# A change to a kernel

A Trainium2 kernel in raw Bass for eight cores. Each change is traced through the code before it is run; then its result is given, and at the end why.

## The inputs

From the reference program:

~~~python
kernel_name = 'mk_recurrent_d1_jaxref_2048_9c1908'
def setup_inputs(seed: int = 0):
    np.random.seed(seed)
    _w = jnp.asarray
    def _L0_attn_setup():
        import jax, jax.numpy as jnp
        import numpy as np
        B, T, FEATS, HEAD = (2, 2048, 2048, 16)
        DIM_HEAD = FEATS // HEAD
        EPS = float(jnp.finfo(jnp.float32).eps)
        def _rms_norm(u, g):
            return u * jax.lax.rsqrt(jnp.mean(u * u, axis=-1, keepdims=True) + EPS) * g
        key = jax.random.key(seed)
        kx, kw = jax.random.split(key)
        x = jax.random.normal(kx, (B, T, FEATS), dtype=jnp.float32)
        W = jax.random.normal(kw, (FEATS, FEATS), dtype=jnp.float32) / np.sqrt(FEATS)
        g1 = jnp.ones((DIM_HEAD,), dtype=jnp.float32)
        g2 = jnp.ones((DIM_HEAD,), dtype=jnp.float32)
        g3 = jnp.ones((DIM_HEAD,), dtype=jnp.float32)
        return {'x': x, 'W': W, 'g1': g1, 'g2': g2, 'g3': g3}
    _L0_attn_in = _L0_attn_setup()
    def _L0_ffn_setup():
        import jax, jax.numpy as jnp
        import numpy as np
        HIDDEN = 2048
        INTER = 8192
        B, S = (4, 1024)
        def _qmatmul(x, w_int8, scale):
            y = jnp.einsum('bsh,ho->bso', x, w_int8.astype(x.dtype))
            return y * scale
        key = jax.random.key(seed)
        ks = jax.random.split(key, 7)
        x = jax.random.normal(ks[0], (B, S, HIDDEN), dtype=jnp.float32)
        w_gate = jax.random.randint(ks[1], (HIDDEN, INTER), -128, 128, dtype=jnp.int32).astype(jnp.int8)
        w_up = jax.random.randint(ks[2], (HIDDEN, INTER), -128, 128, dtype=jnp.int32).astype(jnp.int8)
        w_down = jax.random.randint(ks[3], (INTER, HIDDEN), -128, 128, dtype=jnp.int32).astype(jnp.int8)
        s_gate = jax.random.uniform(ks[4], (INTER,), dtype=jnp.float32) * 0.02 + 0.001
        s_up = jax.random.uniform(ks[5], (INTER,), dtype=jnp.float32) * 0.02 + 0.001
        s_down = jax.random.uniform(ks[6], (HIDDEN,), dtype=jnp.float32) * 0.02 + 0.001
        return {'x': x, 'w_gate': w_gate, 'w_up': w_up, 'w_down': w_down, 's_gate': s_gate, 's_up': s_up, 's_down': s_down}
    _L0_ffn_in = _L0_ffn_setup()
    _d = {
        "L0_attn_x": _L0_attn_in["x"],
        "L0_attn_W": _L0_attn_in["W"],
        "L0_attn_g1": _L0_attn_in["g1"],
        "L0_attn_g2": _L0_attn_in["g2"],
        "L0_attn_g3": _L0_attn_in["g3"],
        "L0_ffn_w_gate": _L0_ffn_in["w_gate"],
        "L0_ffn_w_up": _L0_ffn_in["w_up"],
        "L0_ffn_w_down": _L0_ffn_in["w_down"],
        "L0_ffn_s_gate": _L0_ffn_in["s_gate"],
        "L0_ffn_s_up": _L0_ffn_in["s_up"],
        "L0_ffn_s_down": _L0_ffn_in["s_down"],
    }
    _x0 = _d["L0_attn_x"]
    _d["L0_attn_x"] = jax.random.normal(jax.random.fold_in(jax.random.key(seed), 1), (4, 2048, 2048), dtype=_x0.dtype)
    del _x0
    return _d
~~~

## The kernel

This version passes the check below. Parts that the changes do not touch are left out, as marked.

~~~python
import numpy as np
import ml_dtypes
import concourse.bass as bass
import concourse.mybir as mybir
from concourse.bass_utils import run_bass_kernel_spmd
from contextlib import ExitStack
F32 = mybir.dt.float32
BF16 = mybir.dt.bfloat16
I8 = mybir.dt.int8
AF = mybir.ActivationFunctionType
AX = mybir.AxisListType
ALU = mybir.AluOpType
KB = 1024
NTB = 16
NH = 16
NT = 2048
NC = 2048
ITOT = 8192
SEMAPHORES = (
    "ident_in", "small_in", "consts_set", "gq_set",
    "x_in0", "x_in1", "x_in2", "x_in3", "x_hi0", "x_hi1", "x_hi2", "x_hi3", "xT_in0", "xT_in1",
    "first_in0", "first_in1", "first_in2", "first_gate", "first_up", "first_tanh", "first_gated", "first_fused",
    "ln_part", "ln_mean", "ln_set", "ln_rstd", "xn_half", "xn_set", "xn_turned", "xnT_set", "xnT_copied",
    "w_done", "w_sq", "w_red", "w_rs", "rn_set",
    "shift_max", "shift_set",
    "rnT_in0", "rnT_in1", "rnTq_set", "att_done", "exp_done",
    "cs_done", "cs_kept", "cs_copied", "s_all", "rs_set", "sel_set", "f_high", "f_set", "f_turned", "frow_set", "f_spread", "fbc_set", "z_set", "y_done", "y_set",
    "early_gate", "early_up", "early_tanh", "early_gated", "early_fused",
    "s_done", "s_staged", "s_out0", "s_out1",
    "sd_in", "gu_done", "silu_set", "fuse_set",
    "dn_group", "dn_done", "dn_scaled", "dn_silu", "dn_gated", "dn_out",
)
def build():
    nc = bass.Bass("TRN2", target_bir_lowering=False)
    x_in = nc.dram_tensor("x_in", [NT, NC], F32, kind="ExternalInput")
    wt_in = nc.dram_tensor("wt_in", [NC, NC], F32, kind="ExternalInput")
    ws_in = nc.dram_tensor("ws_in", [NC, NC], F32, kind="ExternalInput")
    g1_in = nc.dram_tensor("g1_in", [128, 1], F32, kind="ExternalInput")
    g2_in = nc.dram_tensor("g2_in", [128, 1], F32, kind="ExternalInput")
    g3_in = nc.dram_tensor("g3_in", [128, 1], F32, kind="ExternalInput")
    wgu_in = nc.dram_tensor("wgu_in", [64, 128, 2, 16, 128], I8, kind="ExternalInput")
    wd_in = nc.dram_tensor("wd_in", [64, 128, 4, 512], I8, kind="ExternalInput")
    sg_in = nc.dram_tensor("sg_in", [128, 64], F32, kind="ExternalInput")
    su_in = nc.dram_tensor("su_in", [128, 64], F32, kind="ExternalInput")
    sd_in = nc.dram_tensor("sd_in", [1, NC], F32, kind="ExternalInput")
    id_in = nc.dram_tensor("id_in", [128, 128], BF16, kind="ExternalInput")
    out_hbm = nc.dram_tensor("out", [1024, NC], F32, kind="ExternalOutput")
    s_dram = nc.dram_tensor("s_dram", [1024, NC], BF16, kind="Internal")
    base = (nc.sbuf_base + 31) & ~31
    def sb(name, shape, dtype, off):
        return nc.alloc_sbuf_tensor_at(name, shape, dtype, offset=base + off)
    xnT_lo = sb("xnT_lo", [128, 16, 1024], BF16, 0)
    rn = sb("rn", [128, 16, 2048], BF16, 32 * KB)
    whT = sb("whT", [128, 16, 2048], BF16, 96 * KB)
    E = sb("E", [128, 24, 1024], BF16, 96 * KB)
    fuse_a = sb("fuse_a", [128, 4, 1024], BF16, 192 * KB)
    fuse_b = sb("fuse_b", [128, 2, 1024], BF16, 202 * KB + 864)
    XS = sb("XS", [128, 2560], BF16, 202 * KB + 864)
    fuse_c = sb("fuse_c", [128, 2, 1024], BF16, 156 * KB)
    fuse_d = sb("fuse_d", [128, 56, 1024], BF16, 32 * KB)
    fuse_e = sb("fuse_e", [128, 1024], BF16, 150 * KB)
    wgu_first = [sb(f"wgu_first{i}", [128, 2, 16, 128], BF16, o * KB)
                 for i, o in enumerate((80, 88, 72))]
    wgu = [sb(f"wgu{i}", [128, 2, 16, 128], BF16, 160 * KB + i * 8 * KB) for i in range(4)]
    wdb = [sb(f"wdb{i}", [128, 4, 512], BF16, 160 * KB + i * 4 * KB) for i in range(8)]
    silu_t = [sb(f"silu_t{i}", [128, 512], F32, 144 * KB + 2 * KB * i) for i in range(2)]
    sd_bc = sb("sd_bc", [128, 2048], F32, 0)
    xr_t = [sb(f"xr_t{i}", [128, 512], F32, 8 * KB + i * 2 * KB) for i in range(4)]
    s_sb = [sb(f"s_sb{i}", [128, 512], BF16, 16 * KB + i * KB) for i in range(4)]
    dsc = [sb(f"dsc{i}", [128, 512], F32, 20 * KB + i * 2 * KB) for i in range(2)]
    dsl = [sb(f"dsl{i}", [128, 512], F32, 24 * KB + i * 2 * KB) for i in range(2)]
    outs_t = [sb(f"outs_t{i}", [128, 512], F32, o * KB) for i, o in enumerate((28, 30, 144, 146))]
    x_t = [sb(f"x_t{i}", [128, 2048], F32, o)
           for i, o in enumerate((160 * KB, 168 * KB, 192 * KB, 32 * KB))]
    xn_t = [sb(f"xn_t{i}", [128, 2048], BF16, 176 * KB + i * 4 * KB) for i in range(2)]
    xnT_t = [sb(f"xnT_t{i}", [128, 16, 128], BF16, 184 * KB + i * 4 * KB) for i in range(2)]
    rnT = [sb(f"rnT{i}", [128, 16, 128], BF16, 160 * KB + i * 4 * KB) for i in range(2)]
    rnTq = [sb(f"rnTq{i}", [128, 16, 128], BF16, 168 * KB + i * 4 * KB) for i in range(2)]
    f_bc = sb("f_bc", [128, 1024], F32, 144 * KB)
    sel = sb("sel", [16, 8, 128], BF16, 148 * KB)
    early_e = sb("early_e", [128, 512], F32, 152 * KB)
    early_g = sb("early_g", [128, 512], F32, 154 * KB)
    ws = [sb(f"ws{i}", [128, 2048], BF16, o * KB) for i, o in enumerate(
        (160, 164, 168, 172, 128, 132, 136, 140, 104))]
    w_sq = [sb(f"w_sq{i}", [128, 512], F32, 203 * KB + i * 2 * KB) for i in range(2)]
    s_stage = [sb(f"s_stage{i}", [128, 2048], BF16, 96 * KB + i * 4 * KB) for i in range(2)]
    sml = 200 * KB
    gv = sb("gv", [128, 4], F32, sml + 64)
    ln_part = [sb(f"ln_part{i}", [128, 4, 6], F32, sml + 640 + 128 * i) for i in range(2)]
    ln_mv = [sb(f"ln_mv{i}", [128, 2], F32, sml + 96 + 32 * i) for i in range(2)]
    ln_sb = [sb(f"ln_sb{i}", [128, 2], F32, sml + 160 + 448 * i) for i in range(2)]
    S1 = [sb(f"S1_{i}", [128, 16], F32, sml + 192 + 64 * i) for i in range(2)]
    S2 = [sb(f"S2_{i}", [128, 16], F32, sml + 320 + 64 * i) for i in range(2)]
    Sc = sb("Sc", [128, 16], F32, sml + 448)
    rS = [sb(f"rS{i}", [128, 16], F32, sml + o) for i, o in enumerate((512, 2432))]
    f_hl = sb("f_hl", [128, 16], BF16, sml + 2304)
    shift = sb("shift", [128, 2], F32, sml + 576)
    ones_c = sb("ones_c", [128, 1], BF16, sml)
    eps = sb("eps", [128, 2], F32, sml + 32)
    rmsS = [sb(f"rmsS{i}", [128, 4], F32, sml + 896 + 32 * i) for i in range(2)]
    rsv = [sb(f"rsv{i}", [128, 8], F32, sml + 960 + 32 * i) for i in range(2)]
    sgv = sb("sgv", [128, 64], F32, sml + 1024)
    suv = sb("suv", [128, 64], F32, sml + 1280)
    ident = sb("ident", [128, 128], BF16, sml + 1536)
    gr1 = sb("gr1", [128, 128], F32, sml + 1792)
    hsg = sb("hsg", [128, 16], F32, sml + 2816)
    hgu = sb("hgu", [128, 16], F32, sml + 2560)
    frow = sb("frow", [16, 128], BF16, sml + 1792)
    gr2 = sb("gr2", [128, 128], F32, sml + 2304)
    with ExitStack() as ctx:
        PS = ctx.enter_context(nc.psum_tensor("PS", [128, 4096], F32))
        sem = {n: ctx.enter_context(nc.semaphore(n)) for n in SEMAPHORES}
        x_ld = [sem["x_in0"], sem["x_in1"], sem["x_in2"], sem["x_in3"]]
        x_hi = [sem["x_hi0"], sem["x_hi1"], sem["x_hi2"], sem["x_hi3"]]
        xT_ld = [sem["xT_in0"], sem["xT_in1"]]
        wt_ld = [ctx.enter_context(nc.semaphore(f"wt_in{i}")) for i in range(8)]
        ws_ld = [ctx.enter_context(nc.semaphore(f"ws_in{i}")) for i in range(16)]
        wgu_ld = [ctx.enter_context(nc.semaphore(f"wgu_in{i}")) for i in range(4)]
        wd_ld = [ctx.enter_context(nc.semaphore(f"wd_in{i}")) for i in range(8)]
        xr_ld = [ctx.enter_context(nc.semaphore(f"xr_in{i}")) for i in range(4)]
        sb_ld = [ctx.enter_context(nc.semaphore(f"sb_in{i}")) for i in range(4)]
        o_st = [ctx.enter_context(nc.semaphore(f"out_st{i}")) for i in range(4)]
        rnT_ld = [sem["rnT_in0"], sem["rnT_in1"]]
        s_st = [sem["s_out0"], sem["s_out1"]]
        block = ctx.enter_context(nc.Block())
        UNITS = ([(tb, q) for q in range(4) for tb in range(4)]
                 + [(tb, q) for tb in range(4, 14) for q in range(4)]
                 + [(14, 0), (14, 1), (15, 0), (15, 1), (14, 2), (14, 3), (15, 2), (15, 3)])
        def unit_bank(i):
            return 512 * ((i + 2) % 6)
        def x_place(tb):
            return tb if tb < 4 else tb % 2
        def x_landed(tb):
            return 16 if tb < 4 else 16 * ((tb - 4) // 2 + 2)
        def last_unit(tb):
            return max(i for i, (tile, q) in enumerate(UNITS) if tile == tb)
        def turn_bank(tb, grp):
            return (2 + 4 * (tb == 1) + grp) % 8
        SLOTS = 24
        def row_block(row):
            return (row + 8) % 16
        def slot_of(s):
            if s < 16:
                return 8 + s // 2, 8 * (s % 2)
            return s - 16, 0
        def column_blocks(s):
            rb, first = slot_of(s)
            if not first:
                return (0, 4)
            return (12, 8) if rb < 12 else (12,)
        def e_slot(h, row):
            return (16 * h + row) % 24
        def first_bank(b, up):
            return 512 * ((6, 0, 4)[b] + up)
        EARLY = 19
        Y_SLOT = (8, 9, 10, 11, 12, 13, 14, 15, 16, 17, 19, 20, 22, 23)
        FILL = (1, 1, 3, 1, 3, 3, 3, 3, 2, 2, 2, 2, 1, 1, 1, 1, 1, 1, 0, 0, 0, 0, 0, 0)
        FILL_0 = (8,) * 2 + (3, 3, 2) * 4 + (2,) * 4 + (1,) * 4 + (2,) * 2
        SUMS = {17: (8, 9, 10, 11), 18: (0, 1), 19: (2,), 20: (3, 4), 21: (5,), 22: (6, 7)}
        def unit_in(h):
            return h + 1
        def U(e):
            return (1, 3, 5)[e] if e < 3 else e + 3
        LATE = EARLY + 3
        def wgu_place(blk):
            return 2 + blk % 2 if blk < 11 else blk % 4
        def wgu_loads(blk):
            return sum(wgu_place(b) == wgu_place(blk) for b in range(blk + 1))
        def fuse_at(blk):
            if blk < 4:
                return fuse_a[:, blk, :]
            if blk < 6:
                return fuse_c[:, blk - 4, :]
            if blk == 10:
                return fuse_e[:, :]
            if blk == 63:
                return fuse_b[:, 0, :]
            return fuse_d[:, {6: 5, 7: 7, 8: 1, 9: 3, 11: 0, 12: 2, 13: 4, 14: 6}.get(blk, blk - 7), :]
        def early_bank(e):
            return 512 * {0: 6, 17: 0}.get(e, 4)
        def late_bank(u):
            return 1024 * ((u - LATE) % 4)
        def down_bank(rt):
            return 512 * ((rt + 4) % 8)
        WS_ORDER = tuple(range(2, 15)) + (1, 15, 0)
        def ws_half(fc, half):
            if fc == 1:
                return fuse_b[:, half, :]
            if 2 <= fc < 7 or fc == 15:
                return rn[:, 2 * min(fc, 7) + half, 1024:2048]
            return ws[fc - 7 if fc else 8][:, 1024 * half:1024 * (half + 1)]
        @block.tensor
        def pe(t):
            t.wait_ge(sem["ident_in"], 16)
            def turn_xn(tb, grp):
# ... lines 196 to 202 left out
                for kk in range(4):
                    k = grp * 4 + kk
                    mm = t.matmul(
                        PS[:, ofs + kk * 128:ofs + (kk + 1) * 128],
                        xn_t[tb % 2][:, 128 * k:128 * (k + 1)], ident[:, :],
                        start=True, stop=True)
                mm.then_inc(sem["xn_turned"], 1)
# ... lines 210 to 276 left out
            def y_matmul(h, m):
                row, n = divmod(m, 2)
                if n == 0:
                    t.wait_ge(sem["z_set"], 16 * h + row + 1)
                if m == 0:
                    t.wait_ge(sem["fbc_set"], h + 1)
                mm = t.matmul(PS[:, 3072 + 512 * n:3584 + 512 * n],
                              rn[:, h, 128 * row_block(row):128 * (row_block(row) + 1)],
                              E[:, e_slot(h, row), 512 * n:512 * (n + 1)],
                              start=(row == 0), stop=(row == 15))
                if m == 31:
                    mm.then_inc(sem["y_done"], 1)
            def early_matmul(e, m):
# ... lines 290 to 304 left out
                elif m == 16:
                    if 2 <= e <= 16:
                        t.wait_ge(sem["frow_set"], e - 1)
                    elif e == 18:
                        t.wait_ge(sem["frow_set"], NH)
                mm = t.matmul(PS[:, pofs:pofs + 512], wgu[wgu_place(blk)][:, up, k, :],
                              xnT_lo[:, k, 512 * half:512 * (half + 1)],
                              start=(k == 0), stop=(k == 15))
# ... lines 313 to 316 left out
            def y_row(h, row):
                for n in range(2):
                    y_matmul(h, 2 * row + n)
            def turn_f(h):
                t.wait_ge(sem["f_set"], h + 1)
                t.wait_ge(sem["early_fused"], h + 2)
                t.matmul(PS[0:16, 2560:2688], f_hl[:, :], ident[:, :],
                         start=True, stop=True).then_inc(sem["f_turned"], 1)
            def spread_f(h):
                t.wait_ge(sem["frow_set"], h + 1)
                if h >= 1:
                    t.wait_ge(sem["y_set"], h)
                else:
                    t.wait_ge(sem["sel_set"], 1)
                for jb in range(8):
                    mm = t.matmul(PS[:, 3072 + 128 * jb:3072 + 128 * (jb + 1)], sel[:, jb, :],
                                  frow[:, :], start=True, stop=True)
                mm.then_inc(sem["f_spread"], 1)
            t.wait_ge(sem["consts_set"], 3)
            for h in range(NH):
                t.wait_ge(sem["rnTq_set"], h + 1)
                fill = 0
                for s in range(SLOTS):
# ... lines 340 to 343 left out
                    rb = slot_of(s)[0]
                    for n, cb in enumerate(column_blocks(s)):
                        mm = t.matmul(
                            PS[:, 1024 * (s % 2) + 512 * n:1024 * (s % 2) + 512 * (n + 1)],
# ... lines 348 to 368 left out
                    for jb in SUMS.get(s, ()):
# ... lines 370 to 372 left out
                        else:
                            parts = [XS[:, 512 * row + 128 * (jb - 8):512 * row + 128 * (jb - 7)]
                                     for row in range(4)]
                        for i, part in enumerate(parts):
                            mm = t.matmul(PS[:, 2048 + jb:2049 + jb], part, ones_c[:, :],
                                          start=(i == 0), stop=(i == len(parts) - 1))
# ... lines 379 to 412 left out
                        mm = t.matmul(
                            PS[:, pofs + 512 * n:pofs + 512 * (n + 1)],
                            lhsT, ws_half(fc, n // 2)[:, 512 * (n % 2):512 * (n % 2 + 1)],
                            start=(fc == WS_ORDER[0]), stop=(fc == 0))
                    if fc == 0:
                        mm.then_inc(sem["s_done"], 1)
            for u in range(LATE, 128):
                blk, half = divmod(u, 2)
                pg = late_bank(u)
                w = wgu[wgu_place(blk)]
                if half == 0:
                    t.wait_ge(wgu_ld[wgu_place(blk)], 16 * wgu_loads(blk))
                if u == LATE:
                    t.wait_ge(sem["s_staged"], 7)
                elif u == LATE + 2:
                    t.wait_ge(sem["s_staged"], 8)
                elif u >= LATE + 4:
                    t.wait_ge(sem["fuse_set"], u - LATE - 3)
                for k in range(16):
                    t.matmul(PS[:, pg:pg + 512], w[:, 0, k, :],
                             xnT_lo[:, k, 512 * half:512 * (half + 1)],
                             start=(k == 0), stop=(k == 15))
                for k in range(16):
                    mm = t.matmul(PS[:, pg + 512:pg + 1024], w[:, 1, k, :],
                                  xnT_lo[:, k, 512 * half:512 * (half + 1)],
                                  start=(k == 0), stop=(k == 15))
                mm.then_inc(sem["gu_done"], 1)
            for oc in range(4):
                for q in range(12):
                    grp = 16 * oc + q
                    t.wait_ge(wd_ld[grp % 8], 16 * (grp // 8 + 1))
                    for rt in range(8):
                        if grp == 0:
                            t.wait_ge(sem["fuse_set"], 125 - LATE + rt // 2)
                        elif q == 0:
                            t.wait_ge(sem["dn_scaled"], 8 * (oc - 1) + rt + 1)
                        for u in range(4):
                            mm = t.matmul(PS[:, down_bank(rt):down_bank(rt) + 512],
                                          fuse_at(4 * q + u)[:, 128 * rt:128 * (rt + 1)],
                                          wdb[grp % 8][:, u, :],
                                          start=(q == 0 and u == 0), stop=False)
                        if rt == 7:
                            mm.then_inc(sem["dn_group"], 1)
                for rt in range(8):
                    for q in range(12, 16):
                        grp = 16 * oc + q
                        if rt == 0:
                            t.wait_ge(wd_ld[grp % 8], 16 * (grp // 8 + 1))
                            if grp == 15:
                                t.wait_ge(sem["fuse_set"], 128 - LATE)
                        for u in range(4):
                            mm = t.matmul(PS[:, down_bank(rt):down_bank(rt) + 512],
                                          fuse_at(4 * q + u)[:, 128 * rt:128 * (rt + 1)],
                                          wdb[grp % 8][:, u, :],
                                          start=False, stop=(q == 15 and u == 3))
                        if q == 15:
                            mm.then_inc(sem["dn_done"], 1)
                        elif rt == 7:
                            mm.then_inc(sem["dn_group"], 1)
        @block.vector
        def dve(v):
            def gains():
                v.wait_ge(sem["small_in"], 112)
                v.tensor_mul(gv[:, 2:3], gv[:, 0:1], gv[:, 1:2]).then_inc(sem["gq_set"], 1)
                v.wait_ge(sem["gq_set"], 1)
                v.tensor_scalar_mul(gv[:, 2:3], gv[:, 2:3], 0.08838834764831843).then_inc(sem["gq_set"], 1)
                v.tensor_mul(gr1[:, :], gr1[:, :], gr2[:, :]).then_inc(sem["shift_max"], 1)
                v.wait_ge(sem["shift_max"], 1)
                v.tensor_scalar_mul(gr2[:, :], gr1[:, :], -1.0).then_inc(sem["shift_max"], 1)
                v.wait_ge(sem["shift_max"], 2)
                v.tensor_tensor(gr1[:, :], gr1[:, :], gr2[:, :], ALU.max).then_inc(sem["shift_max"], 1)
                v.wait_ge(sem["shift_max"], 3)
                v.reduce_max(shift[:, 0:1], gr1[:, :], axis=AX.X).then_inc(sem["shift_max"], 1)
                v.wait_ge(sem["shift_max"], 4)
                v.tensor_scalar(shift[:, 0:1], shift[:, 0:1], -(128.0 ** 0.5), 64.0,
                                ALU.mult, ALU.add).then_inc(sem["shift_set"], 1)
                v.wait_ge(sem["shift_set"], 1)
                v.tensor_scalar_min(shift[:, 1:2], shift[:, 0:1], 0.0).then_inc(sem["shift_set"], 1)
                v.tensor_scalar_mul(hsg[:, :], sgv[:, 0:16], 0.5).then_inc(sem["gq_set"], 1)
                v.wait_ge(sem["gq_set"], 3)
                v.tensor_mul(hgu[:, :], hsg[:, :], suv[:, 0:16]).then_inc(sem["gq_set"], 1)
            def stats(tb):
                for c in range(4):
                    if c == 0:
                        v.wait_ge(x_ld[x_place(tb)], x_landed(tb))
                    elif tb < 4 and c == 2:
                        v.wait_ge(x_hi[tb], 16)
                    v.bn_stats(ln_part[tb % 2][:, c, :],
                               x_t[x_place(tb)][:, 512 * c:512 * (c + 1)]).then_inc(sem["ln_part"], 1)
                v.wait_ge(sem["ln_part"], 4 * tb + 4)
                if tb >= 2:
                    v.wait_ge(sem["xn_set"], tb - 1)
                v.bn_aggr(ln_mv[tb % 2][:, :], ln_part[tb % 2][:, :, :]).then_inc(sem["ln_mean"], 1)
                v.wait_ge(sem["ln_mean"], tb + 1)
                v.tensor_scalar_mul(ln_mv[tb % 2][:, 0:1], ln_mv[tb % 2][:, 0:1],
                                    -1.0).then_inc(sem["ln_set"], 1)
            def copy_xnT(tb, grp):
                ofs = 512 * turn_bank(tb, grp)
                v.wait_ge(sem["xn_turned"], 4 * tb + grp + 1)
                v.tensor_copy(xnT_lo[:, 4 * grp:4 * (grp + 1), 128 * tb:128 * (tb + 1)],
                              PS[:, ofs:ofs + 512]).then_inc(sem["xnT_set"], 1)
            def first_gate(b):
                ofs = first_bank(b, 0)
                v.wait_ge(sem["first_tanh"], b + 1)
                if b:
                    v.wait_ge(sem["first_fused"], b)
                v.scalar_tensor_tensor(
                    w_sq[1][:, :], w_sq[0][:, :], 1.0, PS[:, ofs:ofs + 512],
                    ALU.add, ALU.mult).then_inc(sem["first_gated"], 1)
            def first_product(b):
                ofs = first_bank(b, 1)
                v.wait_ge(sem["first_gated"], b + 1)
                v.wait_ge(sem["first_up"], b + 1)
                v.scalar_tensor_tensor(
                    fuse_at(b)[:, 0:512], PS[:, ofs:ofs + 512],
                    hgu[:, b:b + 1], w_sq[1][:, :],
                    ALU.mult, ALU.mult).then_inc(sem["first_fused"], 1)
            def sums(i):
                v.wait_ge(sem["w_sq"], i + 1)
                v.reduce_sum(rmsS[i % 2][:, :],
                             bass.AP(w_sq[i % 2], 0, [[512, 128], [128, 4], [1, 128]]),
                             axis=AX.X).then_inc(sem["w_red"], 1)
            def norm(i):
                tb, q = UNITS[i]
                v.wait_ge(sem["w_rs"], 2 * i + 2)
                v.tensor_tensor(
                    bass.AP(rn, 4 * q * 2048 + tb * 128, [[32768, 128], [2048, 4], [1, 128]]),
                    bass.AP(PS, unit_bank(i), [[4096, 128], [128, 4], [1, 128]]),
                    bass.AP(rsv[i % 2], 0, [[8, 128], [1, 4], [0, 128]]),
                    ALU.mult).then_inc(sem["rn_set"], 1)
            for tb in range(2):
# ... lines 544 to 558 left out
            def turned_and_scaled(h):
                v.wait_ge(rnT_ld[h % 2], 16 * (h // 2 + 1))
                v.tensor_scalar_mul(rnTq[h % 2][:, :, :], rnT[h % 2][:, :, :],
                                    gv[:, 2:3]).then_inc(sem["rnTq_set"], 1)
            def row_sums(h):
                v.wait_ge(sem["exp_done"], SLOTS * (h + 1))
# ... lines 565 to 576 left out
            def rows_of_f(h):
                v.wait_ge(sem["f_turned"], h + 1)
                if h >= 1:
                    v.wait_ge(sem["f_spread"], h)
                v.tensor_copy(frow[:, :], PS[0:16, 2560:2688]).then_inc(sem["frow_set"], 1)
            def keep_f(h):
                v.wait_ge(sem["f_spread"], h + 1)
                if h >= 1:
                    v.wait_ge(sem["z_set"], 16 * h)
                v.tensor_copy(f_bc[:, :], PS[:, 3072:4096]).then_inc(sem["fbc_set"], 1)
            def scale_row(h, row):
                if row == 0:
                    v.wait_ge(sem["fbc_set"], h + 1)
                rb = row_block(row)
                v.scalar_tensor_tensor(
                    E[:, e_slot(h, row), :], f_bc[:, :], rS[h % 2][:, rb:rb + 1],
                    E[:, e_slot(h, row), :], ALU.add, ALU.mult).then_inc(sem["z_set"], 1)
            def result(h):
                v.wait_ge(sem["y_done"], h + 1)
                v.tensor_scalar_mul(rn[:, h, 0:1024], PS[:, 3072:4096],
                                    gv[:, 3:4]).then_inc(sem["y_set"], 1)
            def early_gate(e):
                pofs = early_bank(e)
                v.wait_ge(sem["early_tanh"], e + 1)
                if e >= 1:
                    v.wait_ge(sem["early_fused"], e)
                v.scalar_tensor_tensor(
                    early_g[:, :], early_e[:, :], 1.0, PS[:, pofs:pofs + 512],
                    ALU.add, ALU.mult).then_inc(sem["early_gated"], 1)
            def early_product(e):
                blk, half = divmod(U(e), 2)
                pofs = early_bank(e) + 512
                v.wait_ge(sem["early_gated"], e + 1)
                v.wait_ge(sem["early_up"], e + 1)
                v.scalar_tensor_tensor(
                    fuse_at(blk)[:, 512 * half:512 * (half + 1)], PS[:, pofs:pofs + 512],
                    hgu[:, blk:blk + 1], early_g[:, :],
                    ALU.mult, ALU.mult).then_inc(sem["early_fused"], 1)
# ... lines 615 to 622 left out
            norm(63)
            v.tensor_tensor(sel[:, :, :], bass.AP(ident, 0, [[128, 16], [1, 8], [0, 128]]),
                            bass.AP(ident, 8, [[128, 16], [1, 8], [0, 128]]),
                            ALU.add).then_inc(sem["sel_set"], 1)
            for h in range(NH):
# ... lines 628 to 670 left out
                    scale_row(NH - 1, row)
            for row in range(14, 16):
                scale_row(NH - 1, row)
            result(NH - 1)
            for tb in range(8):
                v.wait_ge(sem["s_done"], tb + 1)
                if tb >= 2:
                    v.wait_ge(s_st[tb % 2], 16 * (tb // 2))
                v.tensor_copy(s_stage[tb % 2][:, :],
                              PS[:, (tb % 2) * 2048:(tb % 2) * 2048 + 2048]).then_inc(sem["s_staged"], 1)
            for u in range(LATE, 128):
                blk, half = divmod(u, 2)
                pu = late_bank(u) + 512
                v.wait_ge(sem["gu_done"], u - LATE + 1)
                v.wait_ge(sem["silu_set"], u - LATE + 1)
                if u == 78:
                    v.wait_ge(s_st[0], 64)
                    v.wait_ge(s_st[1], 64)
                v.scalar_tensor_tensor(
                    fuse_at(blk)[:, 512 * half:512 * (half + 1)], PS[:, pu:pu + 512],
                    suv[:, blk:blk + 1], silu_t[u % 2][:, :],
                    ALU.mult, ALU.mult).then_inc(sem["fuse_set"], 1)
            v.wait_ge(sem["sd_in"], 16)
            def span(i):
                return (0, 512) if i < 31 else (256 * (i - 31), 256 * (i - 30))
            def scale_bank(i):
                oc, rt = divmod(min(i, 31), 8)
                a, b = span(i)
                v.wait_ge(sem["dn_done"], min(i, 31) + 1)
                if i >= 2:
                    v.wait_ge(sem["dn_out"], i - 1)
                v.tensor_tensor(dsc[i % 2][:, a:b], PS[:, down_bank(rt) + a:down_bank(rt) + b],
                                sd_bc[:, 512 * oc + a:512 * oc + b],
                                ALU.mult).then_inc(sem["dn_scaled"], 1)
            def gate_and_add(i):
                t4 = min(i, 31) % 4
                a, b = span(i)
                v.wait_ge(sem["dn_silu"], i + 1)
                v.wait_ge(sb_ld[t4], 16 * (min(i, 31) // 4 + 1))
                v.tensor_tensor(dsc[i % 2][:, a:b], dsl[i % 2][:, a:b], s_sb[t4][:, a:b],
                                ALU.mult).then_inc(sem["dn_gated"], 1)
                v.wait_ge(xr_ld[t4], 16 * (min(i, 31) // 4 + 1))
                if i >= 4:
                    v.wait_ge(o_st[t4], 16 * (min(i, 31) // 4))
                v.wait_ge(sem["dn_gated"], i + 1)
                v.tensor_tensor(outs_t[t4][:, a:b], dsc[i % 2][:, a:b], xr_t[t4][:, a:b],
                                ALU.add).then_inc(sem["dn_out"], 1)
            scale_bank(0)
            for i in range(33):
                if i == 31:
                    scale_bank(32)
                elif i < 30 and i % 8 != 7:
                    scale_bank(i + 1)
                gate_and_add(i)
                if i == 30 or i < 30 and i % 8 == 7:
                    scale_bank(i + 1)
        @block.scalar
        def act(s):
            s.dma_start(out=ident[:, :], in_=id_in.ap()).then_inc(sem["ident_in"], 16)
            for tb in range(4):
                s.dma_start(out=x_t[tb][:, 1024:2048],
                            in_=x_in[128 * tb:128 * (tb + 1), 1024:2048]).then_inc(x_hi[tb], 16)
            s.dma_start(out=gv[:, 0:1], in_=g1_in.ap()).then_inc(sem["small_in"], 16)
            s.dma_start(out=gv[:, 1:2], in_=g2_in.ap()).then_inc(sem["small_in"], 16)
            s.dma_start(out=gv[:, 3:4], in_=g3_in.ap()).then_inc(sem["small_in"], 16)
            s.dma_start(out=gr1[:, :], in_=bass.AP(g1_in, 0, [[0, 128], [1, 128]])).then_inc(sem["small_in"], 16)
            s.dma_start(out=gr2[:, :], in_=bass.AP(g2_in, 0, [[0, 128], [1, 128]])).then_inc(sem["small_in"], 16)
            s.dma_start(out=sgv[:, :], in_=sg_in.ap()).then_inc(sem["small_in"], 16)
            s.dma_start(out=suv[:, :], in_=su_in.ap()).then_inc(sem["small_in"], 16)
            s.wait_ge(sem["consts_set"], 3)
            s.activation(rsv[0][:, 4:5], eps[:, 0:1], AF.Ln, bias=0.0, scale=1.0)
            def normalize(tb):
                mv, sc = ln_mv[tb % 2], ln_sb[tb % 2]
                s.wait_ge(sem["ln_set"], tb + 1)
                s.activation(sc[:, 0:1], mv[:, 1:2], AF.Ln, bias=eps[:, 0:1],
                             scale=1.0).then_inc(sem["ln_rstd"], 1)
                s.wait_ge(sem["ln_rstd"], 3 * tb + 1)
                s.activation(sc[:, 0:1], sc[:, 0:1], AF.Exp, bias=0.0,
                             scale=-0.5).then_inc(sem["ln_rstd"], 1)
                s.wait_ge(sem["ln_rstd"], 3 * tb + 2)
                s.activation(sc[:, 1:2], mv[:, 0:1], AF.Identity, bias=0.0,
                             scale=sc[:, 0:1]).then_inc(sem["ln_rstd"], 1)
                s.wait_ge(sem["ln_rstd"], 3 * tb + 3)
                if 2 <= tb < 6:
                    s.wait_ge(sem["xn_turned"], 4 * (tb - 1))
                elif tb >= 6:
                    s.wait_ge(xT_ld[tb % 2], 16 * ((tb - 6) // 2 + 1))
                if tb in (1, 3):
                    s.activation(xn_t[tb % 2][:, 0:1024], x_t[tb][:, 0:1024], AF.Identity,
                                 bias=sc[:, 1:2], scale=sc[:, 0:1]).then_inc(sem["xn_half"], 1)
                    s.activation(xn_t[tb % 2][:, 1024:2048], x_t[tb][:, 1024:2048], AF.Identity,
                                 bias=sc[:, 1:2], scale=sc[:, 0:1]).then_inc(sem["xn_set"], 1)
                else:
                    s.activation(xn_t[tb % 2][:, :], x_t[x_place(tb)][:, :], AF.Identity,
                                 bias=sc[:, 1:2], scale=sc[:, 0:1]).then_inc(sem["xn_set"], 1)
            def root(i):
                s.wait_ge(sem["w_red"], i + 1)
                if i >= 2:
                    s.wait_ge(sem["rn_set"], i - 1)
                s.activation(rsv[i % 2][:, 0:4], rmsS[i % 2][:, :], AF.Ln, bias=eps[:, 1:2],
                             scale=1.0).then_inc(sem["w_rs"], 1)
                s.wait_ge(sem["w_rs"], 2 * i + 1)
                s.activation(rsv[i % 2][:, 0:4], rsv[i % 2][:, 0:4], AF.Exp, bias=0.0,
                             scale=-0.5).then_inc(sem["w_rs"], 1)
            def copy_xnT(tb, grp):
                ofs = 512 * turn_bank(tb, grp)
                s.wait_ge(sem["xn_turned"], 4 * tb + grp + 1)
                s.copy(xnT_lo[:, 4 * grp:4 * (grp + 1), 128 * tb:128 * (tb + 1)],
                       PS[:, ofs:ofs + 512]).then_inc(sem["xnT_copied"], 1)
            for tb in range(2):
                normalize(tb)
            for grp in range(2, 4):
                copy_xnT(1, grp)
            for tb in range(2, 4):
                normalize(tb)
            for grp in range(2):
                copy_xnT(3, grp)
            s.wait_ge(sem["gq_set"], 4)
            for b in range(3):
                ofs = first_bank(b, 0)
                s.wait_ge(sem["first_gate"], b + 1)
                if b:
                    s.wait_ge(sem["first_gated"], b)
                s.activation(w_sq[0][:, :], PS[:, ofs:ofs + 512], AF.Tanh, bias=0.0,
                             scale=hsg[:, b:b + 1]).then_inc(sem["first_tanh"], 1)
            for i in range(64):
                pofs = unit_bank(i)
                s.wait_ge(sem["w_done"], i + 1)
                if i >= 2:
                    s.wait_ge(sem["w_red"], i - 1)
                else:
# ... lines 802 to 809 left out
            def early_tanh(e):
                blk, pofs = U(e) // 2, early_bank(e)
                s.wait_ge(sem["early_gate"], e + 1)
                if e >= 1:
                    s.wait_ge(sem["early_gated"], e)
                s.activation(early_e[:, :], PS[:, pofs:pofs + 512], AF.Tanh, bias=0.0,
                             scale=hsg[:, blk:blk + 1]).then_inc(sem["early_tanh"], 1)
# ... lines 817 to 842 left out
            for u in range(LATE, 128):
# ... lines 844 to 848 left out
                s.activation(silu_t[u % 2][:, :], PS[:, pg:pg + 512], AF.Silu,
                             bias=0.0, scale=sgv[:, blk:blk + 1]).then_inc(sem["silu_set"], 1)
            for i in range(33):
                a, b = (0, 512) if i < 31 else (256 * (i - 31), 256 * (i - 30))
# ... lines 853 to 858 left out
        def sp_queue(y):
            def load_x(tb):
                y.dma_start(out=x_t[x_place(tb)][:, :],
                            in_=x_in[128 * tb:128 * (tb + 1), :]).then_inc(x_ld[x_place(tb)], 16)
# ... lines 863 to 880 left out
            def turn(h):
                y.dma_start_transpose(
                    out=rnT[h % 2][:, :, :], in_=rn[:, h, :]).then_inc(rnT_ld[h % 2], 16)
# ... lines 884 to 895 left out
            y.dma_start(out=sd_bc[:, :],
                        in_=bass.AP(sd_in, 0, [[0, 128], [1, 2048]])).then_inc(sem["sd_in"], 16)
            def load_x_and_s(i):
                oc, rt = divmod(i, 8)
                y.dma_start(out=xr_t[i % 4][:, :],
                            in_=x_in[128 * rt:128 * (rt + 1),
                                     512 * oc:512 * (oc + 1)]).then_inc(xr_ld[i % 4], 16)
                y.dma_start(out=s_sb[i % 4][:, :],
                            in_=s_dram[128 * rt:128 * (rt + 1),
                                       512 * oc:512 * (oc + 1)]).then_inc(sb_ld[i % 4], 16)
# ... lines 906 to 918 left out
        def pool(g):
# ... lines 920 to 923 left out
            g.dma_start(out=wgu_first[0][:, :, :, :],
                        in_=wgu_in[0, :, :, :, :]).then_inc(sem["first_in0"], 16)
            g.wait_ge(x_hi[1], 16)
            g.dma_start(out=wgu_first[1][:, :, :, :],
                        in_=wgu_in[1, :, :, :, :]).then_inc(sem["first_in1"], 16)
            g.dma_start(out=wgu_first[2][:, :, :, :],
                        in_=wgu_in[2, :, :, :, :]).then_inc(sem["first_in2"], 16)
            g.wait_ge(x_hi[2], 16)
            for i in range(8):
# ... lines 933 to 935 left out
                g.dma_start(out=whT[:, 8 * kh:8 * kh + 8, 512 * q:512 * (q + 1)],
                            in_=wt_in[1024 * kh:1024 * (kh + 1),
                                      512 * q:512 * (q + 1)].rearrange(
                                "(k p) c -> p k c", k=8)).then_inc(wt_ld[i], 16)
            def load_wgu(blk):
                if blk >= 2:
                    g.wait_ge(wgu_ld[wgu_place(blk)], 16 * (wgu_loads(blk) - 1))
                g.dma_start(out=wgu[wgu_place(blk)][:, :, :, :],
                            in_=wgu_in[blk, :, :, :, :]).then_inc(wgu_ld[wgu_place(blk)], 16)
            def load_ws(fc):
                for half in range(2):
                    g.dma_start(out=ws_half(fc, half),
                                in_=ws_in[128 * fc:128 * (fc + 1),
                                          1024 * half:1024 * (half + 1)]).then_inc(ws_ld[fc], 16)
            g.wait_ge(xT_ld[1], 96)
# ... lines 951 to 960 left out
                    load_ws(i)
            g.wait_ge(sem["early_up"], 15)
            load_wgu(10)
            g.wait_ge(sem["att_done"], SLOTS * (NH - 1))
            load_ws(7)
            load_ws(9)
            g.wait_ge(sem["early_up"], 17)
            load_wgu(11)
            g.wait_ge(sem["att_done"], SLOTS * NH)
            load_ws(8)
            load_ws(10)
            g.wait_ge(sem["cs_done"], NH)
            load_ws(1)
            g.wait_ge(sem["y_done"], NH - 1)
            for fc in range(11, 15):
                load_ws(fc)
            g.wait_ge(sem["y_done"], NH)
            load_ws(15)
            load_ws(0)
            g.wait_ge(sem["s_done"], 8)
            for blk in range(12, 64):
                if blk >= 15:
                    g.wait_ge(sem["gu_done"], 2 * (blk - 14))
                load_wgu(blk)
            for grp in range(64):
                if grp < 8:
                    g.wait_ge(sem["gu_done"], 2 * (50 + grp // 2))
                else:
                    seen = grp - 7
                    g.wait_ge(sem["dn_group"], seen - seen // 16)
                    if seen % 16 == 0:
                        g.wait_ge(sem["dn_done"], seen // 2)
                    g.wait_ge(wd_ld[grp % 8], 16 * (grp // 8))
                g.dma_start(out=wdb[grp % 8][:, :, :],
                            in_=wd_in[grp, :, :, :]).then_inc(wd_ld[grp % 8], 16)
    return nc
_NC_CACHE = {}
def _get_nc():
    if "nc" not in _NC_CACHE:
        _NC_CACHE["nc"] = build()
    return _NC_CACHE["nc"]
def kernel(L0_attn_x, L0_attn_W, L0_attn_g1, L0_attn_g2, L0_attn_g3,
           L0_ffn_w_gate, L0_ffn_w_up, L0_ffn_w_down,
           L0_ffn_s_gate, L0_ffn_s_up, L0_ffn_s_down):
    x = np.ascontiguousarray(np.asarray(L0_attn_x, dtype=np.float32))
    W = np.ascontiguousarray(np.asarray(L0_attn_W, dtype=np.float32))
    g1 = np.asarray(L0_attn_g1, np.float32).reshape(128, 1)
    g2 = np.asarray(L0_attn_g2, np.float32).reshape(128, 1)
    g3 = np.asarray(L0_attn_g3, np.float32).reshape(128, 1)
    wg = np.asarray(L0_ffn_w_gate, np.int8)
    wu = np.asarray(L0_ffn_w_up, np.int8)
    wd = np.asarray(L0_ffn_w_down, np.int8)
    sg = np.asarray(L0_ffn_s_gate, np.float32)
    su = np.asarray(L0_ffn_s_up, np.float32)
    sd = np.asarray(L0_ffn_s_down, np.float32).reshape(1, 2048)
    wt = np.ascontiguousarray(W.T)
    wgu = np.ascontiguousarray(
        np.stack([wg, wu]).reshape(2, 16, 128, 64, 128).transpose(3, 2, 0, 1, 4))
    wd4 = np.ascontiguousarray(
        wd.reshape(16, 4, 128, 4, 512).transpose(3, 0, 2, 1, 4).reshape(64, 128, 4, 512))
    sgv = np.ascontiguousarray(sg.reshape(64, 128).T)
    suv = np.ascontiguousarray(su.reshape(64, 128).T)
    ident = np.eye(128).astype(ml_dtypes.bfloat16)
    common = {
        "wt_in": wt, "ws_in": W, "g1_in": g1, "g2_in": g2, "g3_in": g3,
        "wgu_in": wgu, "wd_in": wd4, "sg_in": sgv, "su_in": suv,
        "sd_in": sd, "id_in": ident,
    }
    in_maps = []
    for c in range(8):
        b, g = c // 2, c % 2
        if g == 0:
            xc = x[b]
        else:
            xc = np.ascontiguousarray(np.concatenate([x[b][1024:], x[b][:1024]], axis=0))
        in_maps.append(dict(common, x_in=xc))
    nc = _get_nc()
    res = run_bass_kernel_spmd(nc, in_maps, core_ids=list(range(8)))
    out = np.empty((4, 2048, 2048), np.float32)
    for c in range(8):
        b, g = c // 2, c % 2
        out[b, 1024 * g:1024 * (g + 1), :] = res.results[c]["out"]
    return out
~~~

## The check

Each version is built for the chip and then run in the instruction-level simulator with its race detector on. The run must end, and the outputs must be finite and agree with the reference within bounds. A version can fail by a data race, a semaphore race, a deadlock, NaN or inf, wrong values, a read of memory that it has not written, or a refusal by the build. The simulator fills memory that was never written with NaN and refuses most reads of bytes that still belong to an earlier tile. The race detector takes semaphore waits and drains, with what follows from them, as order. Queue order serves between TensorE's matmuls and transposes, except in the row-tile case below; on another engine it does not order a compute instruction's write after an earlier compute instruction's read, whatever the distance. It also counts as data races, when nothing orders them, two engines on one PSUM bank and 32-partition quadrant, reads included; two matmuls from different row tiles of one tiling mode into one bank and quadrant; and two Pool instructions in which different Q7 cores both read or both write the same 16 partitions, the cores being counted from each operand's start partition. A wait on an engine's compute instruction covers its earlier compute instructions. Most reads of SBUF or PSUM bytes last written under another tensor's name are refused, padding included.

## Change 1, to the kernel above

~~~diff
--- before.py
+++ after.py
@@ -35,13 +35,10 @@
     x_in = nc.dram_tensor("x_in", [NT, NC], F32, kind="ExternalInput")
     wt_in = nc.dram_tensor("wt_in", [NC, NC], F32, kind="ExternalInput")
     ws_in = nc.dram_tensor("ws_in", [NC, NC], F32, kind="ExternalInput")
-    g1_in = nc.dram_tensor("g1_in", [128, 1], F32, kind="ExternalInput")
-    g2_in = nc.dram_tensor("g2_in", [128, 1], F32, kind="ExternalInput")
-    g3_in = nc.dram_tensor("g3_in", [128, 1], F32, kind="ExternalInput")
+    gs_in = nc.dram_tensor("gs_in", [128, 132], F32, kind="ExternalInput")
+    gr_in = nc.dram_tensor("gr_in", [1, 256], F32, kind="ExternalInput")
     wgu_in = nc.dram_tensor("wgu_in", [64, 128, 2, 16, 128], I8, kind="ExternalInput")
     wd_in = nc.dram_tensor("wd_in", [64, 128, 4, 512], I8, kind="ExternalInput")
-    sg_in = nc.dram_tensor("sg_in", [128, 64], F32, kind="ExternalInput")
-    su_in = nc.dram_tensor("su_in", [128, 64], F32, kind="ExternalInput")
     sd_in = nc.dram_tensor("sd_in", [1, NC], F32, kind="ExternalInput")
     id_in = nc.dram_tensor("id_in", [128, 128], BF16, kind="ExternalInput")
     out_hbm = nc.dram_tensor("out", [1024, NC], F32, kind="ExternalOutput")
@@ -85,7 +82,8 @@
     w_sq = [sb(f"w_sq{i}", [128, 512], F32, 203 * KB + i * 2 * KB) for i in range(2)]
     s_stage = [sb(f"s_stage{i}", [128, 2048], BF16, 96 * KB + i * 4 * KB) for i in range(2)]
     sml = 200 * KB
-    gv = sb("gv", [128, 4], F32, sml + 64)
+    gs = sb("gs", [128, 132], F32, sml + 1008)
+    gv = sb("gv", [128, 4], F32, sml + 1008)
     ln_part = [sb(f"ln_part{i}", [128, 4, 6], F32, sml + 640 + 128 * i) for i in range(2)]
     ln_mv = [sb(f"ln_mv{i}", [128, 2], F32, sml + 96 + 32 * i) for i in range(2)]
     ln_sb = [sb(f"ln_sb{i}", [128, 2], F32, sml + 160 + 448 * i) for i in range(2)]
@@ -98,10 +96,11 @@
     ones_c = sb("ones_c", [128, 1], BF16, sml)
     eps = sb("eps", [128, 2], F32, sml + 32)
     rmsS = [sb(f"rmsS{i}", [128, 4], F32, sml + 896 + 32 * i) for i in range(2)]
-    rsv = [sb(f"rsv{i}", [128, 8], F32, sml + 960 + 32 * i) for i in range(2)]
+    rsv = [sb(f"rsv{i}", [128, 8], F32, sml + o) for i, o in enumerate((960, 64))]
     sgv = sb("sgv", [128, 64], F32, sml + 1024)
     suv = sb("suv", [128, 64], F32, sml + 1280)
     ident = sb("ident", [128, 128], BF16, sml + 1536)
+    gr = sb("gr", [128, 256], F32, sml + 1792)
     gr1 = sb("gr1", [128, 128], F32, sml + 1792)
     hsg = sb("hsg", [128, 16], F32, sml + 2816)
     hgu = sb("hgu", [128, 16], F32, sml + 2560)
@@ -472,7 +471,7 @@
         @block.vector
         def dve(v):
             def gains():
-                v.wait_ge(sem["small_in"], 112)
+                v.wait_ge(sem["small_in"], 32)
                 v.tensor_mul(gv[:, 2:3], gv[:, 0:1], gv[:, 1:2]).then_inc(sem["gq_set"], 1)
                 v.wait_ge(sem["gq_set"], 1)
                 v.tensor_scalar_mul(gv[:, 2:3], gv[:, 2:3], 0.08838834764831843).then_inc(sem["gq_set"], 1)
@@ -730,13 +729,8 @@
             for tb in range(4):
                 s.dma_start(out=x_t[tb][:, 1024:2048],
                             in_=x_in[128 * tb:128 * (tb + 1), 1024:2048]).then_inc(x_hi[tb], 16)
-            s.dma_start(out=gv[:, 0:1], in_=g1_in.ap()).then_inc(sem["small_in"], 16)
-            s.dma_start(out=gv[:, 1:2], in_=g2_in.ap()).then_inc(sem["small_in"], 16)
-            s.dma_start(out=gv[:, 3:4], in_=g3_in.ap()).then_inc(sem["small_in"], 16)
-            s.dma_start(out=gr1[:, :], in_=bass.AP(g1_in, 0, [[0, 128], [1, 128]])).then_inc(sem["small_in"], 16)
-            s.dma_start(out=gr2[:, :], in_=bass.AP(g2_in, 0, [[0, 128], [1, 128]])).then_inc(sem["small_in"], 16)
-            s.dma_start(out=sgv[:, :], in_=sg_in.ap()).then_inc(sem["small_in"], 16)
-            s.dma_start(out=suv[:, :], in_=su_in.ap()).then_inc(sem["small_in"], 16)
+            s.dma_start(out=gs[:, :], in_=gs_in.ap()).then_inc(sem["small_in"], 16)
+            s.dma_start(out=gr[:, :], in_=bass.AP(gr_in, 0, [[0, 128], [1, 256]])).then_inc(sem["small_in"], 16)
             s.wait_ge(sem["consts_set"], 3)
             s.activation(rsv[0][:, 4:5], eps[:, 0:1], AF.Ln, bias=0.0, scale=1.0)
             def normalize(tb):
@@ -1020,10 +1014,12 @@
         wd.reshape(16, 4, 128, 4, 512).transpose(3, 0, 2, 1, 4).reshape(64, 128, 4, 512))
     sgv = np.ascontiguousarray(sg.reshape(64, 128).T)
     suv = np.ascontiguousarray(su.reshape(64, 128).T)
+    gs = np.ascontiguousarray(np.concatenate([g1, g2, g3, g3, sgv, suv], axis=1))
+    gr = np.ascontiguousarray(np.concatenate([g1, g2]).reshape(1, 256))
     ident = np.eye(128).astype(ml_dtypes.bfloat16)
     common = {
-        "wt_in": wt, "ws_in": W, "g1_in": g1, "g2_in": g2, "g3_in": g3,
-        "wgu_in": wgu, "wd_in": wd4, "sg_in": sgv, "su_in": suv,
+        "wt_in": wt, "ws_in": W, "gs_in": gs, "gr_in": gr,
+        "wgu_in": wgu, "wd_in": wd4,
         "sd_in": sd, "id_in": ident,
     }
     in_maps = []
~~~

### Trace

1. The hunks, in order.
   - DRAM: `g1_in`, `g2_in`, `g3_in`, `sg_in`, `su_in` go. `gs_in` [128, 132] and `gr_in` [1, 256] come.
   - SBUF: new `gs` [128, 132] F32 at sml+1008. `gv` moves from sml+64 to sml+1008.
   - `rsv[1]` moves from sml+992 to sml+64; `rsv[0]` stays at sml+960.
   - New `gr` [128, 256] F32 at sml+1792, where `gr1` starts.
   - `gains`: the wait on `small_in` becomes 32 instead of 112.
   - Scalar queue: seven loads into `gv`, `gr1`, `gr2`, `sgv`, `suv` become two, into `gs` and `gr`, 16 each.
   - Host: `gs` and `gr` are packed, and the input map uses them.

2. Byte ranges relative to sml. `gs` takes 132 * 4 = 528 bytes, 1008 to 1536. `gv` takes 1008 to 1024, `sgv` 1024 to 1280, `suv` 1280 to 1536, so the three tile `gs` exactly. `ident` starts at 1536 and is not touched. `gr` takes 1024 bytes, 1792 to 2816; `gr1` is 1792 to 2304 and `gr2` 2304 to 2816. `hsg` at 2816 starts just after. Nothing reaches past the old small area, so no space sum is needed.

3. Does the moved `rsv[1]` overlap a live neighbour? It takes 64 to 96. `eps` ends at 40 and `ln_mv[0]` starts at 96. The old tenant of 64 to 80 was `gv`, now gone from there. `rsv[0]` ends at 992, before `gs` at 1008. `rmsS[1]` ends at 944. The range 64 to 96 has one tenant, and `root(1)` writes `rsv[1][:, 0:4]` before `norm(1)` reads it behind `w_rs` at 4. This move is clean.

4. Host values. `np.concatenate([g1, g2, g3, g3, sgv, suv], axis=1)` gives 1+1+1+1+64+64 = 132 columns. Column 0 is g1, column 1 g2, column 3 g3, as `gv[:, 0:1]`, `gv[:, 1:2]` and `gv[:, 3:4]` expect. Column 2 holds a spare g3, which `tensor_mul(gv[:, 2:3], ...)` overwrites. Columns 4 to 67 fall at byte 1008+16 = 1024, the start of `sgv`; columns 68 to 131 fall at 1280, the start of `suv`. `gr_in` is g1 then g2 in one row; replicated by `[[0, 128], [1, 256]]`, its halves sit on `gr1` and `gr2`. Numerically the bytes are in the right places.

5. Semaphore count. Two loads add 16 each, 32 in all, and the single printed wait is `v.wait_ge(sem["small_in"], 32)`. The Trainium skill's DMA page says that two DMAs sharing a semaphore make intermediate values ambiguous, and that only the full count shows that all data landed. Here 32 is the full sum of both, so neither can be outstanding when it is met. No step of the change waits at 16. The scalar engine reads `hsg` only after `gq_set` at 4, which follows from the same wait. No race appears on bytes or on the semaphore.

6. DMA legality. Both destinations are SBUF, with dim 0 as partitions and contiguous rows. The source of the second has step 0 in its outer dim, a broadcast, which a source may have. Both sides are F32, so no cast is asked of the scalar queue. The addresses sml+1008 and sml+1792 are multiples of 4.

7. Who writes the bytes that `gains` reads, and under which name? The printed writer of 1008 to 1536 is `s.dma_start(out=gs[:, :], ...)`, under the name `gs`. The first reader is `v.tensor_mul(gv[:, 2:3], gv[:, 0:1], gv[:, 1:2])`, which reads 1008 to 1016 through `gv`. `gs` and `gv` are two separate `alloc_sbuf_tensor_at` calls with separate names, not a view of one tensor. Before the change, `s.dma_start(out=gv[:, 0:1], ...)` and its companions wrote under `gv`. Those lines are removed, and no printed line writes `gv[:, 0:1]` or `gv[:, 1:2]` any more. The check refuses most reads of bytes last written under another tensor's name.

8. Could an omitted line write them under `gv`? The omitted scalar parts (802 to 809, 817 to 842 and on) come after the read of `gq_set`. The opening lines of `pool` and the body of `sp_queue` are partly unseen, but the diff prints every changed line and none adds such a write. The old kernel loaded `gv` only by the removed DMAs, whose seven increments made up the old count of 112. So the omission does not supply a writer for columns 0 and 1.

9. The same question for the other aliases. `v.tensor_mul(gr1[:, :], gr1[:, :], gr2[:, :])` reads bytes whose last writer is `gr`. `hsg` is formed from `sgv[:, 0:16]`, whose last writer is `gs`. `hgu` reads `suv[:, 0:16]`, and later `AF.Silu` uses `sgv[:, blk:blk + 1]` as scale and the fuse product uses `suv[:, blk:blk + 1]`. `result` reads `gv[:, 3:4]`. All have the same mismatch, but all come after the first `tensor_mul`.

10. Does overlap of names elsewhere in the passing code show that such reads are accepted? The printed overlays each get a fresh write under the reading name. `E` lies over `whT` and is written as `E`. `XS` lies over `fuse_b`, and its printed read is under `XS`. `ws_half` returns `fuse_b[:, half, :]` or slices of `rn` to both the loader and the matmul, so writer and reader share a name even where the content is foreign. Nothing printed reads one name's data through another, so the overlays offer no exemption for `gs` and `gr`.

11. Order of events. Before `gains`, the first Vector work on `x_t` and the constants is unchanged. The dummy `activation(rsv[0][:, 4:5], eps[:, 0:1], ...)` uses its unchanged places. No deadlock stands in front: both DMAs are issued unconditionally and the wait of 32 is met. The build has no printed objection to overlapping placements, since overlays at fixed offsets are used throughout. Values, counts and layout are consistent, so the fault met first is the read of `gv[:, 0:1]` while its bytes belong to `gs`. It is certain on every schedule. The forecast is a refused read of another tensor's data in `gains`.

Verdict before the run: it reads memory that it has not written, or goes out of bounds (chance of passing: 4 in 100).

### Result

The version was refused by the build.

~~~text
AssertionError: SBUF tensor gs_116 offset=222320 not aligned to 32
  line 1033, in kernel: nc = _get_nc()
  line 994, in _get_nc: _NC_CACHE["nc"] = build()
  line 85, in build: gs = sb("gs", [128, 132], F32, sml + 1008)
  line 48, in sb: return nc.alloc_sbuf_tensor_at(name, shape, dtype, offset=base + off)
~~~

## Trying a fix

The message refuses `gs` at byte 222320. Line 48 computes `base + off`; with `sml` = 204800 and 1008 added, `base` is 16512, a multiple of 32. The offset 1008 leaves 16 over 32, so the new line `gs = sb("gs", [128, 132], F32, sml + 1008)` sets the fault off. `gv` at the same offset would be refused next. Lowering `gs` to sml+992 uses the room that `rsv[1]` left: 528 bytes end at 1520, or 1536 padded, where `ident` starts. `suv` would then need 1264, which no tensor placed by `sb` may start at. Slices of `gs` need no alignment of their own. They also mend steps 7 and 9: `gs` and `gr` were loaded but read as `gv`, `sgv`, `suv`, `gr1` and `gr2`.

~~~diff
--- before.py
+++ after.py
@@ -83,6 +83,6 @@
     s_stage = [sb(f"s_stage{i}", [128, 2048], BF16, 96 * KB + i * 4 * KB) for i in range(2)]
     sml = 200 * KB
-    gs = sb("gs", [128, 132], F32, sml + 1008)
-    gv = sb("gv", [128, 4], F32, sml + 1008)
+    gs = sb("gs", [128, 132], F32, sml + 992)
+    gv = gs[:, 0:4]
     ln_part = [sb(f"ln_part{i}", [128, 4, 6], F32, sml + 640 + 128 * i) for i in range(2)]
     ln_mv = [sb(f"ln_mv{i}", [128, 2], F32, sml + 96 + 32 * i) for i in range(2)]
@@ -98,13 +98,13 @@
     rmsS = [sb(f"rmsS{i}", [128, 4], F32, sml + 896 + 32 * i) for i in range(2)]
     rsv = [sb(f"rsv{i}", [128, 8], F32, sml + o) for i, o in enumerate((960, 64))]
-    sgv = sb("sgv", [128, 64], F32, sml + 1024)
-    suv = sb("suv", [128, 64], F32, sml + 1280)
+    sgv = gs[:, 4:68]
+    suv = gs[:, 68:132]
     ident = sb("ident", [128, 128], BF16, sml + 1536)
     gr = sb("gr", [128, 256], F32, sml + 1792)
-    gr1 = sb("gr1", [128, 128], F32, sml + 1792)
+    gr1 = gr[:, 0:128]
     hsg = sb("hsg", [128, 16], F32, sml + 2816)
     hgu = sb("hgu", [128, 16], F32, sml + 2560)
     frow = sb("frow", [16, 128], BF16, sml + 1792)
-    gr2 = sb("gr2", [128, 128], F32, sml + 2304)
+    gr2 = gr[:, 128:256]
     with ExitStack() as ctx:
         PS = ctx.enter_context(nc.psum_tensor("PS", [128, 4096], F32))
~~~

`gs` now starts at a multiple of 32 between `rsv[0]` and `ident`, and every reader uses the name its load wrote. Slicing a slice is already done on `fuse_at(blk)` and `ws_half(fc, n // 2)`. Both loads are covered by the count of 32. The remaining risk is a left-out line that needs a whole tensor where a slice now stands, or one that waits for the old count of `small_in`. Neither is likely, so a pass is expected. Chance of passing: 90 in 100.

The patched version passed the check.

The run confirms that the aligned start with slices builds and agrees with the reference within bounds; the patched version was not run on a chip. The patch cures the fault for the check: it adds no wait and keeps both packed loads, the count of 32 and the host packing. It gives up only the separate tensors `gv`, `sgv`, `suv`, `gr1` and `gr2`. With `gs` at sml+992 and 132 columns, separate tensors `sgv` and `suv` placed by `sb` would have to start at 1008 and 1264, and the build would refuse both, so with `sb` as it stands alignment alone asks for those two slices. For `gv`, `gr1` and `gr2` the slices rest on the check's stated rule about names, which no run tested alone.

## Why change 1 failed

The deciding rule comes from the message: an SBUF tensor placed at a fixed offset as `sb` places it here must start at a multiple of 32. Since `base` is rounded up by `(nc.sbuf_base + 31) & ~31` and `sml` is 32 * 6400, only the small offset matters. Before the change each small tensor had its own start at such a multiple, `gv` at `sml + 64` among them. Packing put 16 bytes of gains directly before `sgv` at 1024.

On a chip. The build refuses this version, so no program exists and nothing reaches a chip.

The trace in hindsight. Step 2 took 1008 as a start and checked only overlaps. Step 6 tested "multiples of 4", an operand rule, and not the allocator's own. Step 11 then said "The build has no printed objection to overlapping placements", which answers overlap and leaves alignment unvisited. The printed code shows the habit: `base` is rounded up to 32, and the other small tensors use offsets such as 64, 96, 160, 608, 2304 and 2432, all multiples of 32. Among the printed small offsets, 1008, shared by `gs` and `gv`, is the one that is not.

The second fault, in steps 7 to 9, is a read through `gv`, `gr1`, `gr2`, `sgv` or `suv` of bytes written as `gs` or `gr`. It follows from the check's stated rule but was not run, since the build stopped first. The patched version does not have it: those names are now slices of `gs` and `gr`. Ranking it as the fault "met first" was wrong.

To carry over. When a change places or moves an SBUF tensor at a fixed offset, take each new start, base included, modulo 32 before looking at overlaps, names or values; element alignment is a weaker test than the allocator's.
